# A change to a kernel

A Trainium2 kernel in Tile. Each change is traced through the code before it is run; then its result is given, and at the end why.

## The kernel

This version passes the check below. Parts that the changes do not touch are left out, as marked.

~~~python
import math
from contextlib import ExitStack, contextmanager
import concourse.bass as bass
import concourse.tile as tile
from concourse import mybir
from concourse._compat import with_exitstack
from concourse.bass import ds, ts
from concourse.masks import make_identity
F32 = mybir.dt.float32
F32R = mybir.dt.float32r
AF = mybir.ActivationFunctionType
ALU = mybir.AluOpType
AX = mybir.AxisListType
PSUM = bass.MemoryType.PSUM
DRAM = bass.MemoryType.DRAM
TWO_PI_1 = 6.28125
TWO_PI_2 = math.floor((2 * math.pi - TWO_PI_1) * 2**20) / 2**20
TWO_PI_3 = 2 * math.pi - TWO_PI_1 - TWO_PI_2
ROUND = 1.5 * 2**23
@with_exitstack
def kernel_body(
    ctx: ExitStack,
# ... lines 23 to 51 left out
):
    nc = tc.nc
    P = 128
    N, C, S = x.shape
    CR = w1T.shape[1]
    NT = S // P
    IC = 512
    NIC = S // IC
    NP = NT // 2
    H, D = 16, 8
    NPAIR = H // 2
    QB = 2 * IC
    NQB = S // QB
    QT = QB // P
    NF = f1T.shape[1] // P
    TG = 4
    NTG = NT // TG
    SC = IC // N
    const = ctx.enter_context(tc.tile_pool(name="const", bufs=1))
    small = ctx.enter_context(tc.tile_pool(name="small", bufs=2))
    once = ctx.enter_context(tc.tile_pool(name="once", bufs=1))
    stats = ctx.enter_context(tc.tile_pool(name="stats", bufs=4))
    by_channel = ctx.enter_context(tc.tile_pool(name="by_channel", bufs=1))
    dram = ctx.enter_context(tc.tile_pool(name="dram", bufs=1, space=DRAM))
    here = {}
    @contextmanager
    def stage(name, sides={}, others={}, **pools):
        before = dict(here)
        with ExitStack() as stack:
            for kind, (shape, bufs) in pools.items():
                space = PSUM if kind.startswith("ps_") else bass.MemoryType.SB
                pool = stack.enter_context(
                    tc.tile_pool(
# ... lines 85 to 96 left out
    def get(kind, name):
        if callable(here[kind]):
            return here[kind](name)
        pool, shape = here[kind]
        return pool.tile(shape, F32, tag=kind, name=name)
    def big_tile(name):
        return get("big", name)
    def mid_tile(name):
        return get("mid", name)
    def half_tile(name):
        return get("half", name)
    def pair_psum(name):
        return get("ps_pair", name)
    def one_psum(name):
        return get("ps_one", name)
    GAP = 12 * IC
    BIG, MID, HALF, ONE = (P, S), (P, 2, IC), (P, IC), (P, IC)
    def load(ap, name, shape=None):
        t = const.tile(list(shape or ap.shape), F32, tag=name, name=name)
        nc.gpsimd.dma_start(out=t, in_=ap)
        return t
    def load_row(ap, name):
        return load(ap.partition_broadcast(P), name, (P, ap.shape[-1]))
    def load_twice(ap, name, axis):
        shape = list(ap.shape)
        shape[axis] *= 2
        t = const.tile(shape, F32, tag=name, name=name)
        for i in range(2):
            part = t[:, ts(i, CR)] if axis else t[ts(i, CR), :]
            nc.gpsimd.dma_start(out=part, in_=ap)
        return t
# ... lines 128 to 131 left out
    ba_row = const.tile([33, P], F32, tag="ba_row", name="ba_row")
# ... lines 133 to 137 left out
    for i, b in enumerate((b1_sb, b2_sb)):
        t = const.tile([P, 1], F32, tag=f"minus_b{i}", name=f"minus_b{i}")
# ... lines 140 to 143 left out
    f1_sb = const.tile([P, P], F32, tag="f1_sb", name="f1_sb")
    ry_sb = once.tile([P, 1], F32, tag="ry_sb", name="ry_sb")
# ... lines 146 to 156 left out
    ident = const.tile([P, P], F32, tag="ident", name="ident")
    make_identity(nc, ident)
    ones = const.tile([P, P], F32, tag="ones", name="ones")
    nc.vector.memset(ones, 1.0)
    half_pi = const.tile([P, 1], F32, tag="half_pi", name="half_pi")
    nc.vector.memset(half_pi, math.pi / 2)
    minus_half = const.tile([P, NT], F32, tag="minus_half", name="minus_half")
    nc.vector.memset(minus_half, -0.5)
    grp = const.tile([P, P // 4, 4], F32, tag="grp", name="grp")
# ... lines 166 to 177 left out
    V = D + 1
    t2_dram = dram.tile([N * P, S], F32, tag="t2", name="t2_dram")
    last_dram = dram.tile([N * P, S], F32, tag="last", name="last_dram")
    x0_dram = [dram.tile([P, S], F32, tag=f"x0_{i}", name=f"x0_dram{i}") for i in range(2)]
    x1_dram = [dram.tile([P, S], F32, tag=f"x1_{i}", name=f"x1_dram{i}") for i in range(2)]
    parts_dram = dram.tile([2 * P, S], F32, tag="parts", name="parts_dram")
    inverses = const.tile([P, N * NIC, TG], F32, tag="inverses", name="inverses")
    wx_stats = const.tile([P, N * NIC, 6], F32, tag="wx_stats", name="wx_stats")
    def rsqrt(var, eps, shape, name, pool=small):
        v = pool.tile(shape, F32, tag=f"var{shape[-1]}", name=f"v_{name}")
        nc.vector.tensor_scalar(v, var, eps, None, ALU.add)
        r = pool.tile(shape, F32, tag=f"rstd{shape[-1]}", name=f"r_{name}")
        nc.gpsimd.tensor_tensor(r, v, minus_half[: shape[0], : shape[1]], ALU.pow)
        return r
    def cos_steps(dst, arg, k, r):
        nc.vector.tensor_scalar(k, arg, 1.0 / (2 * math.pi), ROUND, ALU.mult, ALU.add)
        nc.vector.tensor_scalar(k, k, ROUND, None, ALU.subtract)
        nc.vector.scalar_tensor_tensor(r, k, -TWO_PI_1, arg, ALU.mult, ALU.add)
        yield
        nc.vector.scalar_tensor_tensor(r, k, -TWO_PI_2, r, ALU.mult, ALU.add)
        nc.vector.scalar_tensor_tensor(r, k, -TWO_PI_3, r, ALU.mult, ALU.add)
        yield
        nc.vector.scalar_tensor_tensor(r, r, -1.0, r, ALU.mult, ALU.max)
        yield
        nc.scalar.activation(dst, r, AF.Sin, bias=half_pi[: dst.shape[0]], scale=-1.0)
    def token_stats(src, n_tiles, eps, name):
        st = stats.tile([P, n_tiles, 6], F32, tag=f"st{n_tiles}", name=f"st_{name}")
        mv = stats.tile([P, n_tiles, 2], F32, tag=f"mv{n_tiles}", name=f"mv_{name}")
        for k in range(n_tiles):
            nc.vector.bn_stats(st[:, k, :], src[:, k, :])
            nc.vector.bn_aggr(mv[:, k, :], st[:, k, :])
        return mv, rsqrt(mv[:, :, 1], eps, [P, n_tiles], name, stats)
    def normalise(dst, src, mv, rstd, n_tiles):
        for k in range(n_tiles):
            nc.vector.tensor_scalar(
                dst[:, k, :], src[:, k, :], mv[:, k, 0:1], rstd[:, k : k + 1], ALU.subtract, ALU.mult
            )
    def normalise_act(dst, src, mv, rstd, n_tiles, name):
        less = stats.tile([P, n_tiles], F32, tag=f"less{n_tiles}", name=f"less_{name}")
        nc.vector.scalar_tensor_tensor(less, mv[:, :, 0], -1.0, rstd, ALU.mult, ALU.mult)
        for k in range(n_tiles):
            at = slice(k, k + 1)
            nc.scalar.activation(
                dst[:, k, :], src[:, k, :], AF.Identity, bias=less[:, at], scale=rstd[:, at]
            )
    def transposed(src, name, kind="ps_one"):
        pt = get(kind, name)
        for k in range(TG):
            nc.tensor.transpose(pt[:, ts(k, P)], src[:, k, :], ident)
        return pt
    def blocks(ap):
        return ap.rearrange("p (k e) -> p k e", e=P)
    def row4(bc):
        return bc.unsqueeze(1).broadcast_to([P, TG, P])
    ck = once.tile([P, 1], F32, tag="ck", name="ck")
    cr = once.tile([P, 1], F32, tag="cr", name="cr")
    cry = once.tile([P, 1], F32, tag="cry", name="cry")
    for _ in cos_steps(cry, ry_sb, ck, cr):
        pass
    nc.vector.tensor_scalar(f1_sb, f1_sb, cry, None, ALU.mult)
    def prelu(dst, src, plus, minus, bias, minus_slope):
        b0, b1 = bias
        nc.scalar.activation(plus, src, AF.Relu, bias=b0)
        nc.scalar.activation(minus, src, AF.Relu, bias=b1, scale=-1.0)
        nc.vector.scalar_tensor_tensor(dst, minus, minus_slope, plus, ALU.mult, ALU.add)
    def prelu_vector(dst, src, minus, minus_slope):
        nc.vector.tensor_scalar(minus, src, 0.0, minus_slope, ALU.min, ALU.mult)
        nc.vector.scalar_tensor_tensor(dst, src, 0.0, minus, ALU.max, ALU.subtract)
    def norm_stats(n, xs):
        st = once.tile([P, NIC, 6], F32, tag="gst", name=f"gst{n}")
# ... lines 248 to 250 left out
        mv = once.tile([P, 2], F32, tag="gmv", name=f"gmv{n}")
# ... lines 252 to 254 left out
        gm = once.tile([P, 1], F32, tag="gm", name=f"gm{n}")
        nc.vector.tensor_copy(gm, pg[:, 0:1])
        dm = once.tile([P, 1], F32, tag="dm", name=f"dm{n}")
        nc.vector.tensor_tensor(dm, mv[:, 0:1], gm, ALU.subtract)
        tv = once.tile([P, 1], F32, tag="tv", name=f"tv{n}")
# ... lines 260 to 310 left out
        state = {}
# ... lines 312 to 328 left out
                nc.vector.tensor_tensor(total, state["first"], p, ALU.add)
# ... lines 330 to 333 left out
        def weigh(ic, jp, p):
            if jp == 0:
                state["acc", ic] = get("ps_acc", f"acc{n}_{ic}")
            for j in range(2):
                nc.tensor.matmul(
                    state["acc", ic],
                    asmT[:, ts(2 * jp + j, P)],
                    p[:, j, :],
                    start=jp == 0 and j == 0,
                    stop=jp == NP - 1 and j == 1,
                )
        def take(ic):
            acc = state.pop(("acc", ic))
            state["sum", ic] = half_tile(f"taken{n}_{ic}")
            nc.scalar.copy(state["sum", ic], acc)
        before = []
# ... lines 350 to 360 left out
        for it in before:
# ... lines 362 to 364 left out
    def row_max(n, ic, e1, e2):
        maxima = once.tile([P, TG, 4], F32, tag="mx", name=f"mx{n}_{ic}")
        for it in range(TG):
# ... lines 368 to 378 left out
        nm = once.tile([P, TG], F32, tag="nm", name=f"nm{n}_{ic}")
# ... lines 380 to 386 left out
    def tokens(im, i, sums):
        n, q, cols = im["n"], im["q"], ts(i, IC)
        last = i == NTG - 1
# ... lines 390 to 394 left out
        total, taken = sums.pop(i), sums.pop(("sum", i))
        ps = get("ps_tok", f"sum{n}_{i}")[:, 0:P]
        tv = total.rearrange("p j (k c r) -> p j c k r", c=4, r=32)
# ... lines 398 to 407 left out
        by_token = once.tile([P, P], F32, tag="sums", name=f"sums{n}_{i}")
        nc.vector.transpose(by_token, ps)
        if n == "r":
            inv = stats.tile([P, TG], F32, tag="inverse", name=f"inv{n}_{i}")
# ... lines 412 to 441 left out
        for _ in range(3):
            next(steps)
            yield
        for _ in range(3 if i == NTG - 1 else 0):
# ... lines 446 to 452 left out
        for d in range(2, D):
            nc.vector.tensor_tensor(qv[:, :, d], qv[:, :, d - 1], c[:, :, d], ALU.mult)
            if d > 2:
                nc.gpsimd.tensor_tensor(qv[:, :, 0], qv[:, :, 0], c[:, :, d], ALU.mult)
            if d == 4:
                yield
        yield
        yield
        rows = parts_dram.rearrange("(h y d) s -> y h d s", y=2, d=D)
        pt = transposed(blocks(q[:, cols]), f"pq{n}_{i}", "ps_tok")
        high, low = get("thalf", f"high{n}_{i}"), get("thalf", f"low{n}_{i}")
        pv = pt.rearrange("p (a s c) -> p a s c", a=4, s=4)
# ... lines 465 to 467 left out
        nc.vector.tensor_tensor(lv, pv, hv, ALU.subtract)
        for y, part in enumerate((high, low)):
            nc.sync.dma_start(out=rows[y][:, :, cols], in_=part)
    def attention(n, q, xs, tail, upcoming):
        qb = blocks(q)
        fixed, _ = here["fixed"]
        behind = [[(b + 1 + i) % NQB for i in range(2 if b < NQB // 2 else 1)] for b in range(NQB)]
        met_by = [[b for b in range(NQB) if k in behind[b]] for k in range(NQB)]
        misc = get("ps_misc", f"misc{n}")
        turns = []
        q_aug, mirror = [], []
        def fixed_tiles():
            i = len(mirror)
            t = fixed.tile([P, NT * 2 * V + 32 - V], F32, tag=f"q_aug{i}", name=f"q_aug{n}_{i}")
            nc.gpsimd.memset(t, 1.0)
            q_aug.append(t)
            t = fixed.tile([P, QB // 32, 2, 32], F32, tag=f"mirror{i}", name=f"mirror{n}_{i}")
            nc.gpsimd.memset(t, 0.0)
            mirror.append(t)
        def prepare(pair):
            own = qb[:, :, ts(pair, 2 * D)].rearrange("p (k a) (h d) -> p a k h d", a=4, d=D)
            qa = q_aug[pair % 2]
            qv = qa[:, 0 : NT * 2 * V].rearrange("p (k s h e) -> p s k h e", s=4, h=2, e=V)
            def copy_q(k0, k1):
                for a in range(4):
                    for s in range(4):
                        nc.gpsimd.tensor_copy(
                            qv[ts(a, 32), s, k0:k1, :, 0:D], own[ts(s, 32), a, k0:k1]
                        )
            keys = [get("keys", f"keys{n}_{pair}_{b}") for b in range(NQB)]
            queries = [get("queries", f"queries{n}_{pair}_{b}") for b in range(NQB)]
            def load_queries(b):
                for h in range(2):
                    for x in range(2):
                        for y in range(2):
                            row = ((2 * pair + h) * 2 + y) * D
                            src = parts_dram[row : row + D, ts(2 * b + x, IC)]
                            nc.sync.dma_start(
                                out=queries[b][ds(64 * h + 32 * x + 16 * y, 16), :],
                                in_=src.unsqueeze(0).broadcast_to([2, D, IC]),
                            )
            def load_keys(b):
                for h in range(2):
                    row = (2 * pair + h) * 2 * D
                    src = parts_dram[row : row + 2 * D, ts(b, QB)]
                    nc.sync.dma_start(
                        out=keys[b][ts(h, 64), :], in_=src.unsqueeze(0).broadcast_to([4, 2 * D, QB])
                    )
            there = NQB if pair else NQB - 1
            load_keys(1)
            load_queries(0)
            for b in [0] + list(range(2, there)):
                load_keys(b)
            for b in range(1, there):
                load_queries(b)
            copy_q(0, NTG if pair else NTG - 1)
            def rest():
                if pair == 0:
                    copy_q(NTG - 1, NTG)
                    load_keys(NQB - 1)
                    load_queries(NQB - 1)
            later = get("later", f"later{n}_{pair}")
            denom = get("denom", f"denom{n}_{pair}")
            return (keys, queries, qa, later, denom), rest
        def mirror_weights(pair, b):
            w = mirror[(pair * NQB + b) % 2]
            wv = w.rearrange("p (s t) h m -> p s t h m", s=4)
            own = qb[:, ts(b, QT), ts(pair, 2 * D)].rearrange("p t (h d) -> p t h d", d=D)
            for a in range(4):
                for s in range(4):
                    nc.gpsimd.tensor_copy(wv[ts(a, 32), s, :, :, ts(a, D)], own[ts(s, 32)])
            return w
        pending = []
        def run_pending(turn, count):
            taken = 0
            if pending and pending[0][0] <= turn:
                steps = pending[0][1]
                while steps and taken < count:
                    steps.pop(0)()
                    taken += 1
                if not steps:
                    pending.pop(0)
            return taken
        flips, groups = [], []
        def run_flips(most):
            while most and flips:
                g, k, es = flips[0]
                if g >= 2 and groups[g - 2]["steps"]:
                    return
                group = groups[g]
                if k == 0:
                    group["e"] = [get("flipped", f"t{group['name']}_{h}") for h in range(2)]
                for h in range(2):
                    nc.vector.transpose(group["e"][h][:, k, :], es[h])
                if k == TG - 1:
                    pending.append((turn + 2, group["steps"], group["block"]))
                flips.pop(0)
                most -= 1
        def mirror_step(state, s):
            if s == 0:
                state["acc"] = misc[:, ts(len(turns) % 2, P)]
                turns.append(0)
            for h in range(2):
                for x in range(2):
                    nc.tensor.matmul(
                        state["acc"][ts(2 * h + x, 32), :],
                        state["w"][:, QT * (s // 4) + TG * x + s % 4, h, :],
                        state["e"][h][:, :, ds(IC * x + 32 * s, 32)],
                        start=s == 0,
                        stop=s == 15,
                        skip_group_check=True,
                    )
            if s == 15:
                dst = state["later"][:, ts(state["batch"], P)]
                if state["slot"] == 0:
                    nc.vector.tensor_copy(dst, state["acc"])
                else:
                    nc.vector.tensor_tensor(dst, dst, state["acc"], ALU.add)
        def weigh(it):
            if it["first"]:
                it["in"]["acc"] = get("ps_acc", "acc{}_{}_{}".format(n, *it["block"]))
            for h in range(2):
                for x in range(2):
                    nc.tensor.matmul(
                        it["in"]["acc"][ts(2 * h + x, 32), :],
                        it["qa"][:, ds((2 * it["jt"] + h) * V, 32)],
                        it["e"][h][:, ts(x, IC)],
                        start=it["first"],
                        stop=it["last"],
                        skip_group_check=True,
                    )
        def mirrored_sums(pair, b, denom):
            total = denom[:, 0, ts(b, QT), :]
            for slot in range(1, len(met_by[b])):
                by_key = small.tile([P, QT, 2], F32, tag="by_key", name=f"by_key{n}_{pair}_{b}")
                nc.gpsimd.tensor_tensor(by_key, total, denom[:, slot, ts(b, QT), :], ALU.add)
                total = by_key
            by_token = small.tile([P, QT, 2], F32, tag="by_token", name=f"by_token{n}_{pair}_{b}")
            src = total.rearrange("p (x s) h -> p s x h", s=4)
            dst = by_token.rearrange("p (x a) h -> p a x h", a=4)
            for a in range(4):
                for s in range(4):
                    nc.gpsimd.tensor_copy(dst[ts(s, 32), a], src[ts(a, 32), s])
            return by_token
        def finish(pair, b, block, later, denom):
            o = half_tile(f"o{n}_{pair}_{b}")
            nc.vector.transpose(o, block["acc"])
            tag = "own" if b else "own_0"
            own = once.tile([P, QT, 2, V], F32, tag=tag, name=f"own{n}_{pair}_{b}")
            ov = o.rearrange("p (s a m) -> p s a m", s=4, a=4)
            for h in range(2):
                for x in range(2):
                    for s in range(4):
                        nc.gpsimd.tensor_copy(
                            own[ts(s, 32), ts(x, 4), h, :], ov[ts(2 * h + x, 32), s, :, 0:V]
                        )
            def mirrored():
                while any(g["steps"] and g["block"] <= (pair, met_by[b][-1]) for g in groups):
                    run_flips(TG)
                    run_pending(turn + 2, 16)
                sums = mirrored_sums(pair, b, denom)
                turned = get("turned", f"turned{n}_{pair}_{b}")
                nc.vector.transpose(turned, later[:, ts(b, 2 * P)])
                tv = turned.rearrange("p (y k a d) -> p k y a d", y=2, k=4, a=4)
                other = get("turned", f"other{n}_{pair}_{b}")[:, 0 : QT * 2 * D]
                to = other.rearrange("p (y a h d) -> p h y a d", y=2, a=4, h=2)
                for x in range(2):
                    for h in range(2):
                        for k in range(4):
                            nc.gpsimd.tensor_copy(to[ts(k, 32), h], tv[ts(2 * h + x, 32), k])
                    at = other.rearrange("p (t h d) -> p t h d", h=2, d=D)
                    nc.gpsimd.tensor_tensor(own[:, :, :, 0:D], own[:, :, :, 0:D], at, ALU.add)
                nc.gpsimd.tensor_tensor(own[:, :, :, D], own[:, :, :, D], sums, ALU.add)
            def result():
                inv = small.tile([P, QT, 2], F32, tag="inv", name=f"inv{n}_{pair}_{b}")
                nc.vector.reciprocal(inv, own[:, :, :, D])
                nc.vector.tensor_tensor(
                    qb[:, ts(b, QT), ts(pair, 2 * D)].rearrange("p t (h d) -> p t h d", d=D),
                    own[:, :, :, 0:D],
                    inv.unsqueeze(3).broadcast_to([P, QT, 2, D]),
                    ALU.mult,
                )
            if b:
                ends.append((turn, mirrored))
                ends.append((turn + 6, result))
            else:
                first.extend([mirrored, result])
        def order(b):
            own = list(range(QT * b, QT * (b + 1)))
            rest = [jt for k in behind[b] for jt in range(QT * k, QT * (k + 1))]
            each = len(rest) // QT
            return [
                jt for k in range(QT) for jt in rest[each * k : each * (k + 1)] + own[k : k + 1]
            ]
        def exps(name, last):
            k = turn % 5 - 3
            if k < 0 or last or (k and tail):
                return [get("exps", f"e{name}_{h}") for h in range(2)]
            return [xs[:, ts(2 * k + h, QB)] for h in range(2)]
        waiting = []
        turn = 0
        credit = 0.0
        ends, first = [], []
        fixed_tiles()
        ready, rest = prepare(0)
        w = mirror_weights(0, 0)
        for pair in range(NPAIR):
            keys, queries, qa, later, denom = ready
            for b in range(NQB):
                block = {"acc": None}
                tiles = order(b)
                end_of_all = pair == NPAIR - 1 and b == NQB - 1
                coming = (pair, b + 1) if b < NQB - 1 else (pair + 1, 0)
                if coming[0] == NPAIR:
                    coming = None
                for at, jt in enumerate(tiles):
                    assert not (tail and jt // QT == NQB - 1)
                    name = f"{n}_{pair}_{b}_{jt}"
                    cols = ts(jt % QT, P)
                    off = jt // QT != b
                    slot = met_by[jt // QT].index(b) if off else None
                    ss = [pair_psum(f"s{name}_{h}") for h in range(2)]
                    for h in range(2):
                        for x in range(2):
                            r = ts(2 * h + x, 32)
                            nc.tensor.matmul(
                                ss[h][:, x, :],
                                keys[jt // QT].bitcast(F32R)[r, cols],
                                queries[b].bitcast(F32R)[r, :],
                                start=True,
                                stop=True,
                            )
                    es = exps(name, end_of_all and at >= 2)
                    for h in range(2):
                        nc.scalar.activation(
                            es[h],
                            ss[h].rearrange("p x c -> p (x c)"),
                            AF.Exp,
                            scale=1.0 / math.sqrt(D),
                            accum_out=denom[:, slot, jt, h : h + 1] if off else None,
                        )
                    rates = (2.9, 2.2) if len(behind[b]) == 2 else (2.2, 1.9)
                    credit = min(credit + rates[0 if off else 1], 4.0)
                    if at == 1:
                        credit = max(credit, 3.0)
                    if len(waiting) == 2:
                        it = waiting.pop(0)
                        weigh(it)
                        if it["last"]:
                            finish(*it["block"])
                    credit -= run_pending(turn, int(credit))
                    turn += 1
                    while ends and ends[0][0] < turn:
                        ends.pop(0)[1]()
                    if b == 0 and at == 10 and pair:
                        ends.append((turn, first.pop(0)))
                        ends.append((turn + 6, first.pop(0)))
                    if at == 6 and b == 1 and pair + 1 < NPAIR:
                        upcoming_pair = prepare(pair + 1)[0]
                    old = any(group["steps"] and group["block"] < (pair, b) for group in groups)
                    if at >= 10 and coming and not old:
                        if len(mirror) < 2:
                            fixed_tiles()
                        w_next = mirror_weights(*coming)
                        coming = None
                    if off:
                        if jt % TG == 0:
                            group = {
                                "name": name,
                                "w": w,
                                "slot": slot,
                                "batch": jt // TG,
                                "later": later,
                                "block": (pair, b),
                            }
                            group["steps"] = [
                                lambda g=group, s=s: mirror_step(g, s) for s in range(16)
                            ]
                            groups.append(group)
                        flips.append((len(groups) - 1, jt % TG, es))
                    if at:
                        run_flips(2)
                    if tail and turn > 2 and next(tail, tail) is tail:
                        tail = None
                        rest()
                    if end_of_all and (at == 2 or at >= QT):
                        next(upcoming, None)
                    fresh = {
                        "in": block,
                        "qa": qa,
                        "jt": jt,
                        "e": es,
                        "first": jt == tiles[0],
                        "last": jt == tiles[-1],
                        "block": (pair, b, block, later, denom),
                    }
                    waiting.append(fresh)
                assert not coming
                w = w_next
            if pair + 1 < NPAIR:
                ready = upcoming_pair
        for it in waiting:
            weigh(it)
        finish(*it["block"])
        while flips or pending:
            next(upcoming, None)
            run_flips(TG)
            run_pending(turn + 2, 16)
        for _ in upcoming:
            pass
        first[0]()
        ends.append((0, first[1]))
        for _, end in ends[:-2]:
            end()
        return [end for _, end in ends[-2:]]
    def feed_forward(im, i, t2_rows, last, final):
        n, cols = im["n"], ts(i, IC)
        def norm(dst, src, mv, rstd, name):
            if final:
                normalise_act(blocks(dst), blocks(src), mv, rstd, TG, f"{name}{n}_{i}")
            else:
                normalise(blocks(dst), blocks(src), mv, rstd, TG)
        x1 = get("x1", f"fx1_{n}_{i}")
        nc.sync.dma_start(out=x1, in_=im["x1"][:, cols])
        nc.gpsimd.tensor_tensor(blocks(x1), blocks(x1), row4(bc_bc), ALU.add)
        pt = transposed(blocks(im["q"][:, cols]), f"pc{n}_{i}")
        cT = get("fhalf", f"cT{n}_{i}")
        nc.scalar.copy(cT, pt)
# ... lines 796 to 810 left out
        z, zk, zr = (
            small.tile([P, TG, D], F32, tag=name, name=f"{name}{n}_{i}") for name in ("z", "zk", "zr")
# ... lines 813 to 816 left out
        for _ in range(3):
# ... lines 818 to 886 left out
    def token_products(n, i, tokens):
        pw = one_psum(f"pwx{n}_{i}")
        nc.tensor.matmul(pw, WT_sb, tokens, start=True, stop=True)
        nc.vector.bn_stats(wx_stats[:, n * NIC + i, :], pw)
    shift = const.tile([P, 1], F32, tag="shift", name="shift")
    WsT = const.tile([P, P], F32, tag="WsT", name="WsT")
    def fold_norm():
        bmv = once.tile([P, 2], F32, tag="bmv", name="bmv")
        nc.vector.bn_aggr(bmv, wx_stats)
        scale = once.tile([P, 1], F32, tag="scale", name="scale")
        nc.vector.tensor_tensor(scale, rsqrt(bmv[:, 1:2], 1e-5, [P, 1], "bn"), gamma_sb, ALU.mult)
        nc.vector.tensor_tensor(shift, bmv[:, 0:1], scale, ALU.mult)
        nc.vector.tensor_tensor(shift, beta_sb, shift, ALU.subtract)
        Ws = half_tile("Ws")[:, 0:P]
        nc.vector.tensor_scalar(Ws, W_sb, scale, None, ALU.mult)
        pw = one_psum("pws")
        nc.tensor.transpose(pw[:, 0:P], Ws, ident)
        nc.vector.tensor_copy(WsT, pw[:, 0:P])
    def load_x(n, rows):
        xs = by_channel.tile([P, S], F32, tag="xs", name=f"xs{n}")
        for i in range(4):
            nc.sync.dma_start(out=xs[:, ts(i, S // 4)], in_=x_rows[rows, ts(i, S // 4)])
        return xs
    def open_image(n, rows, side, xs, norm=None):
        stack = ExitStack()
        pool = stack.enter_context(tc.tile_pool(name=f"image{n}", bufs=1, side=side, reuse_waits="tile"))
        at = n % 2 if isinstance(n, int) else 0
        return {
# ... lines 915 to 917 left out
            "q": pool.tile([P, S], F32, tag="q", name=f"q{n}"),
# ... lines 919 to 924 left out
    C, L = 64, S // 64
    def feed_forwards(im, final=False):
        n, rows = im["n"], im["rows"]
        def last(n, i, pt):
            cols = ts(i, IC)
            dst = held["every"][:, n, cols] if final else get("fhalf", f"last{n}_{i}")
            if n == "r":
                nc.scalar.copy(dst, pt)
            else:
                nc.scalar.copy(
                    dst.rearrange("p (t c) -> p c t", t=L), pt.rearrange("p (c t) -> p c t", t=L)
                )
            if not final:
                nc.sync.dma_start(out=last_dram[rows, cols], in_=dst)
            return dst
        order = [(i + NTG // NQB) % NTG for i in range(NTG)]
        return [feed_forward(im, i, t2_dram[rows, :], last, final) for i in order]
    def step_first(queue):
        while queue:
            if next(queue[0], queue) is not queue:
                return True
            queue.pop(0)
        return False
    def in_steps(waiting, every, most):
        active, count = [], [0]
        def step():
            if waiting and len(active) < most and (count[0] % every == 0 or not active):
                active.append(waiting.pop(0))
            count[0] += 1
            for g in list(active):
                if next(g, active) is active:
                    active.remove(g)
            return bool(waiting or active)
        return step
    def first_stage(im, before):
        n = im["n"]
        ffn = dict(x1=(HALF, 2), fhalf=(HALF, 6), hT=(MID, 2))
        sums = dict(sums=(MID, 2), half=(HALF, 2), thalf=(HALF, 6))
        rest = dict(e=(BIG, 2), big=(BIG, 1), mid=(MID, 5))
        pools = {**ffn, "gap": ((P, GAP), 1), **rest, **sums}
        psum = dict(ps_acc=(ONE, 1), ps_pair=(MID, 2), ps_one=(ONE, 2), ps_tok=(ONE, 1))
        engines = {nc.tensor.engine, nc.scalar.engine, nc.vector.engine}
        with stage(f"conv{n}", **pools, **psum), tc.manual_schedule(engines=engines):
            nc.vector.memset(get("gap", f"gap{n}")[:, 0:1], 0.0)
            own, calls = [], [0]
            step_late = in_steps(feed_forwards(before) if before else [], 15, 2)
            def meanwhile(steps=1):
                calls[0] += 1
                if before and calls[0] in (10, 11):
                    before["left"].pop(0)()
                for _ in range(steps):
                    step_first(own)
                step_late()
            norm = im["norm"] or list(norm_stats(n, im["xs"]))[-1]
            layer0(
                n,
# ... lines 981 to 983 left out
                n == "r",
                lambda ic, sums: own.append(tokens(im, ic, sums)),
                meanwhile,
            )
            *own, tail = own
            for g in own:
                for _ in g:
                    pass
            while step_late():
                pass
            while not next(tail):
                pass
        return tail
    def second_stage(im, tail, upcoming):
        n = im["n"]
        pools = dict(
            queries=((P, IC), 6),
            keys=((P, QB), 6),
            fixed=((P,), 1),
            exps=((P, QB), 6),
            denom=((P, 2, NT, 2), 2),
            later=((P, NT * 32), 2),
            half=(HALF, 1),
            turned=((P, 2 * P), 2),
            flipped=((P, TG, QB), 4),
            ps_acc=(ONE, 1),
            ps_pair=(MID, 3),
            ps_misc=(ONE, 1),
        )
        sides = {"keys": "right"} if im["side"] == "left" else {}
        room = []
        def scratch(name):
            if not room:
                for k in range(2):
                    t = get("keys", f"room{n}_{k}")
                    room.extend(t[:, ts(j, IC)] for j in range(2))
                room.append(get("queries", f"room{n}_2"))
                room.extend(room[0:2])
            return room.pop(0)
        others = {"thalf": scratch, "ps_tok": lambda name: pair_psum(name)[:, 0, :]}
        with stage(f"attn{n}", sides, others, **pools):
            engines = {e.engine for e in (nc.tensor, nc.scalar, nc.vector, nc.gpsimd)}
            with tc.manual_schedule(engines=engines):
                im["left"] = attention(n, im["q"], im["xs"], tail, upcoming)
# ... lines 1028 to 1040 left out
    held = {}
    ends = ctx.enter_context(ExitStack())
    def hold_every():
        pool = ends.enter_context(tc.tile_pool(name="every", bufs=1))
        held["every"] = pool.tile([P, N, S], F32, tag="every", name="every")
        for n in range(N - 1):
            for i in range(2):
                cols = ts(i, S // 2)
                nc.scalar.dma_start(out=held["every"][:, n, cols], in_=last_dram[ts(n, P), cols])
    x_rows = x.rearrange("n c s -> (n c) s")
    t2_rows = [t2_dram[ts(n, P), :] for n in range(N)]
    before = None
    x_next = {"xs": load_x(0, ts(0, P))}
    def prepare_image(n):
        x_next.update(xs=load_x(n, ts(n, P)))
        yield
        for step in norm_stats(n, x_next["xs"]):
            x_next["norm"] = step
            yield
    for n in range(N):
        image = open_image(n, ts(n, P), "right" if n % 2 else "left", **x_next)
        tail = first_stage(image, before)
# ... lines 1063 to 1066 left out
        before = image
# ... lines 1068 to 1072 left out
    WARM, TOL = 16, 1e-6
    LEAST, MOST = 1e-25, 1e25
    every = held["every"]
    by_run = every.rearrange("p n (i t c) -> p n i t c", t=L, c=IC // L)
    least = const.tile([P, 1], F32, tag="least", name="least")
    bad = const.tile([1, 2], F32, tag="bad", name="bad")
    bad_int = const.tile([1, 1], mybir.dt.int32, tag="bad_int", name="bad_int")
    NS = 2
    NN = N // NS
    with stage("runs", t2=((P, 2 * IC), 4 * N), half=(HALF, 2 * NS + 2), ps_one=(ONE, 2 * NS)):
# ... lines 1083 to 1092 left out
        def tokens_at(k, t):
            return by_run[:, ts(k, NN), :, t % L, :]
        def chunks(ap):
            return ap.rearrange("p n (i c) -> p n i c", c=IC // L)
        wx = {}
        def begin(k, t):
            wx[k] = one_psum(f"wx{k}_{t + WARM}")[:, 0 : NN * C]
            out_k = wx[k].rearrange("p (n i c) -> p n i c", n=NN, c=IC // L)
            nc.tensor.matmul(
                out_k, WsT, tokens_at(k, t), start=True, stop=t == -WARM, skip_group_check=True
            )
        def add_tokens(t0, t1):
            for n, i, t2 in t2s:
                at = t2.rearrange("p (i c t) -> p i t c", i=2, t=L)[:, :, t0:t1]
                nc.vector.tensor_tensor(at, at, by_run[:, n, ts(i, 2), t0:t1], ALU.add)
# ... lines 1108 to 1129 left out
        in_range = small.tile([P, 1], F32, tag="in_range", name="in_range")
# ... lines 1131 to 1154 left out
    state = const.tile([P, N], F32, tag="state", name="state")
# ... lines 1156 to 1198 left out
def kernel(**inputs):
# ... lines 1200 to 1207 left out
    def column(name):
        return a[name].reshape(-1, 1)
    def row(name):
        return a[name].reshape(1, -1)
# ... lines 1212 to 1242 left out
    for name, v in laid:
        v = _np.ascontiguousarray(v)
        arrays[f"in_{name}_dram"] = v
        args.append(
            nc.dram_tensor(
# ... lines 1248 to 1250 left out
    args.append(nc.dram_tensor("out_0_dram", (n, c, h * w), F32, kind="ExternalOutput").ap())
# ... lines 1252 to 1256 left out
~~~

## The check

Each version is built for the chip and then run in the instruction-level simulator with its race detector on. The run must end, and the outputs must be finite and agree with the reference within bounds. A version can fail by a data race, a semaphore race, a deadlock, NaN or inf, wrong values, a read of memory that it has not written, or a refusal by the build. The simulator fills memory that was never written with NaN and refuses most reads of bytes that still belong to an earlier tile. Tile gives a tile its slot at its first write; tiles of one tag take their slots in the order in which the code first writes them, while other ready work may be reordered; a deadlock over slots is found when the kernel is built. The race detector takes semaphore waits and drains, with what follows from them, as order. Queue order serves between TensorE's matmuls and transposes, except in the row-tile case below; on another engine it does not order a compute instruction's write after an earlier compute instruction's read, whatever the distance. It also counts as data races, when nothing orders them, two engines on one PSUM bank and 32-partition quadrant, reads included; two matmuls from different row tiles of one tiling mode into one bank and quadrant; and two Pool instructions in which different Q7 cores both read or both write the same 16 partitions, the cores being counted from each operand's start partition. A wait on an engine's compute instruction covers its earlier compute instructions. Most reads of SBUF or PSUM bytes last written under another tensor's name are refused, padding included.

## Change 1, to the kernel above

~~~diff
--- before.py
+++ after.py
@@ -471,8 +471,7 @@
     def attention(n, q, xs, tail, upcoming):
         qb = blocks(q)
         fixed, _ = here["fixed"]
-        behind = [[(b + 1 + i) % NQB for i in range(2 if b < NQB // 2 else 1)] for b in range(NQB)]
-        met_by = [[b for b in range(NQB) if k in behind[b]] for k in range(NQB)]
+        met_by = [sorted((k - i) % NQB for i in range(3)) for k in range(NQB)]
         misc = get("ps_misc", f"misc{n}")
         turns = []
         q_aug, mirror = [], []
@@ -527,6 +526,7 @@
                     load_keys(NQB - 1)
                     load_queries(NQB - 1)
             later = get("later", f"later{n}_{pair}")
+            nc.gpsimd.memset(later, 0.0)
             denom = get("denom", f"denom{n}_{pair}")
             return (keys, queries, qa, later, denom), rest
         def mirror_weights(pair, b):
@@ -570,7 +570,7 @@
             for h in range(2):
                 for x in range(2):
                     nc.tensor.matmul(
-                        state["acc"][ts(2 * h + x, 32), :],
+                        state["acc"][ts(2 * x + h, 32), :],
                         state["w"][:, QT * (s // 4) + TG * x + s % 4, h, :],
                         state["e"][h][:, :, ds(IC * x + 32 * s, 32)],
                         start=s == 0,
@@ -578,11 +578,11 @@
                         skip_group_check=True,
                     )
             if s == 15:
-                dst = state["later"][:, ts(state["batch"], P)]
-                if state["slot"] == 0:
-                    nc.vector.tensor_copy(dst, state["acc"])
-                else:
-                    nc.vector.tensor_tensor(dst, dst, state["acc"], ALU.add)
+                whole = state["batch"][0] == state["batch"][1]
+                for x in range(1 if whole else 2):
+                    rows = slice(0, P) if whole else ts(x, P // 2)
+                    dst = state["later"][rows, ts(state["batch"][x], P)]
+                    nc.vector.tensor_tensor(dst, dst, state["acc"][rows, :], ALU.add)
         def weigh(it):
             if it["first"]:
                 it["in"]["acc"] = get("ps_acc", "acc{}_{}_{}".format(n, *it["block"]))
@@ -590,18 +590,22 @@
                 for x in range(2):
                     nc.tensor.matmul(
                         it["in"]["acc"][ts(2 * h + x, 32), :],
-                        it["qa"][:, ds((2 * it["jt"] + h) * V, 32)],
+                        it["qa"][:, ds((2 * it["tiles"][x] + h) * V, 32)],
                         it["e"][h][:, ts(x, IC)],
                         start=it["first"],
                         stop=it["last"],
                         skip_group_check=True,
                     )
+        def third_sum(b):
+            return 2 * NT + (b - NQB // 2) * TG
         def mirrored_sums(pair, b, denom):
-            total = denom[:, 0, ts(b, QT), :]
-            for slot in range(1, len(met_by[b])):
-                by_key = small.tile([P, QT, 2], F32, tag="by_key", name=f"by_key{n}_{pair}_{b}")
-                nc.gpsimd.tensor_tensor(by_key, total, denom[:, slot, ts(b, QT), :], ALU.add)
-                total = by_key
+            total = small.tile([P, QT, 2], F32, tag="by_key", name=f"by_key{n}_{pair}_{b}")
+            nc.gpsimd.tensor_tensor(
+                total, denom[:, ts(b, QT), :], denom[:, ds(NT + b * QT, QT), :], ALU.add
+            )
+            if b >= NQB // 2:
+                odd = total[:, TG:QT, :]
+                nc.gpsimd.tensor_tensor(odd, odd, denom[:, ds(third_sum(b), TG), :], ALU.add)
             by_token = small.tile([P, QT, 2], F32, tag="by_token", name=f"by_token{n}_{pair}_{b}")
             src = total.rearrange("p (x s) h -> p s x h", s=4)
             dst = by_token.rearrange("p (x a) h -> p a x h", a=4)
@@ -612,7 +616,7 @@
         def finish(pair, b, block, later, denom):
             o = half_tile(f"o{n}_{pair}_{b}")
             nc.vector.transpose(o, block["acc"])
-            tag = "own" if b else "own_0"
+            tag = f"own{b}" if b < 2 else "own"
             own = once.tile([P, QT, 2, V], F32, tag=tag, name=f"own{n}_{pair}_{b}")
             ov = o.rearrange("p (s a m) -> p s a m", s=4, a=4)
             for h in range(2):
@@ -621,20 +625,26 @@
                         nc.gpsimd.tensor_copy(
                             own[ts(s, 32), ts(x, 4), h, :], ov[ts(2 * h + x, 32), s, :, 0:V]
                         )
-            def mirrored():
+            def mirrored(room=None):
                 while any(g["steps"] and g["block"] <= (pair, met_by[b][-1]) for g in groups):
                     run_flips(TG)
                     run_pending(turn + 2, 16)
                 sums = mirrored_sums(pair, b, denom)
-                turned = get("turned", f"turned{n}_{pair}_{b}")
+                if room is None:
+                    turned = get("turned", f"turned{n}_{pair}_{b}")
+                else:
+                    turned = room[:, 0 : 2 * P]
                 nc.vector.transpose(turned, later[:, ts(b, 2 * P)])
                 tv = turned.rearrange("p (y k a d) -> p k y a d", y=2, k=4, a=4)
-                other = get("turned", f"other{n}_{pair}_{b}")[:, 0 : QT * 2 * D]
+                if room is None:
+                    other = get("other", f"other{n}_{pair}_{b}")
+                else:
+                    other = room[:, ds(2 * P, QT * 2 * D)]
                 to = other.rearrange("p (y a h d) -> p h y a d", y=2, a=4, h=2)
                 for x in range(2):
                     for h in range(2):
                         for k in range(4):
-                            nc.gpsimd.tensor_copy(to[ts(k, 32), h], tv[ts(2 * h + x, 32), k])
+                            nc.gpsimd.tensor_copy(to[ts(k, 32), h], tv[ts(2 * x + h, 32), k])
                     at = other.rearrange("p (t h d) -> p t h d", h=2, d=D)
                     nc.gpsimd.tensor_tensor(own[:, :, :, 0:D], own[:, :, :, 0:D], at, ALU.add)
                 nc.gpsimd.tensor_tensor(own[:, :, :, D], own[:, :, :, D], sums, ALU.add)
@@ -647,18 +657,29 @@
                     inv.unsqueeze(3).broadcast_to([P, QT, 2, D]),
                     ALU.mult,
                 )
-            if b:
-                ends.append((turn, mirrored))
-                ends.append((turn + 6, result))
+            if b == 2:
+                ends.append((turn + 8, mirrored))
+                ends.append((turn + 12, result))
+            elif b > 2:
+                late[0:0] = [mirrored, result]
             else:
-                first.extend([mirrored, result])
+                late.extend([mirrored, result])
         def order(b):
-            own = list(range(QT * b, QT * (b + 1)))
-            rest = [jt for k in behind[b] for jt in range(QT * k, QT * (k + 1))]
-            each = len(rest) // QT
-            return [
-                jt for k in range(QT) for jt in rest[each * k : each * (k + 1)] + own[k : k + 1]
+            own = [(QT * b + k, QT * b + TG + k) for k in range(TG)]
+            halves = [(v, v) for v in range(2 * b + 2, 2 * b + (5 if b < NQB // 2 else 4))]
+            halves.insert(2, (2 * b + 1, 2 * b + (5 if b < NQB // 2 else 4)))
+            rest = [
+                tuple(v % (2 * NQB) * TG + k for v in vs) for vs in halves for k in range(TG)
             ]
+            each = len(rest) // TG
+            return [u for k in range(TG) for u in rest[each * k : each * (k + 1)] + own[k : k + 1]]
+        def sums_at(b, jt):
+            behind = (jt // QT - b) % NQB
+            if behind < 2:
+                return (1 - behind) * NT + jt
+            if jt % QT < TG:
+                return NT + jt
+            return third_sum(jt // QT) + jt % TG
         def exps(name, last):
             k = turn % 5 - 3
             if k < 0 or last or (k and tail):
@@ -667,7 +688,7 @@
         waiting = []
         turn = 0
         credit = 0.0
-        ends, first = [], []
+        ends, late = [], []
         fixed_tiles()
         ready, rest = prepare(0)
         w = mirror_weights(0, 0)
@@ -680,33 +701,33 @@
                 coming = (pair, b + 1) if b < NQB - 1 else (pair + 1, 0)
                 if coming[0] == NPAIR:
                     coming = None
-                for at, jt in enumerate(tiles):
-                    assert not (tail and jt // QT == NQB - 1)
-                    name = f"{n}_{pair}_{b}_{jt}"
-                    cols = ts(jt % QT, P)
-                    off = jt // QT != b
-                    slot = met_by[jt // QT].index(b) if off else None
+                for at, unit in enumerate(tiles):
+                    assert not (tail and any(jt // QT == NQB - 1 for jt in unit))
+                    name = f"{n}_{pair}_{b}_{unit[0]}_{unit[1]}"
+                    off = unit[1] != unit[0] + TG or unit[0] // QT != b
                     ss = [pair_psum(f"s{name}_{h}") for h in range(2)]
                     for h in range(2):
                         for x in range(2):
                             r = ts(2 * h + x, 32)
                             nc.tensor.matmul(
                                 ss[h][:, x, :],
-                                keys[jt // QT].bitcast(F32R)[r, cols],
+                                keys[unit[x] // QT].bitcast(F32R)[r, ts(unit[x] % QT, P)],
                                 queries[b].bitcast(F32R)[r, :],
                                 start=True,
                                 stop=True,
                             )
                     es = exps(name, end_of_all and at >= 2)
+                    split = off and unit[0] != unit[1]
                     for h in range(2):
-                        nc.scalar.activation(
-                            es[h],
-                            ss[h].rearrange("p x c -> p (x c)"),
-                            AF.Exp,
-                            scale=1.0 / math.sqrt(D),
-                            accum_out=denom[:, slot, jt, h : h + 1] if off else None,
-                        )
-                    rates = (2.9, 2.2) if len(behind[b]) == 2 else (2.2, 1.9)
+                        for x in range(2 if split else 1):
+                            nc.scalar.activation(
+                                es[h][:, ts(x, IC)] if split else es[h],
+                                ss[h][:, x, :] if split else ss[h].rearrange("p x c -> p (x c)"),
+                                AF.Exp,
+                                scale=1.0 / math.sqrt(D),
+                                accum_out=denom[:, sums_at(b, unit[x]), h : h + 1] if off else None,
+                            )
+                    rates = (3.35, 2.6) if b < NQB // 2 else (3.15, 2.55)
                     credit = min(credit + rates[0 if off else 1], 4.0)
                     if at == 1:
                         credit = max(credit, 3.0)
@@ -719,9 +740,9 @@
                     turn += 1
                     while ends and ends[0][0] < turn:
                         ends.pop(0)[1]()
-                    if b == 0 and at == 10 and pair:
-                        ends.append((turn, first.pop(0)))
-                        ends.append((turn + 6, first.pop(0)))
+                    if b == 0 and pair and at in (7, 12, 17):
+                        ends.append((turn, late.pop(0)))
+                        ends.append((turn + 5, late.pop(0)))
                     if at == 6 and b == 1 and pair + 1 < NPAIR:
                         upcoming_pair = prepare(pair + 1)[0]
                     old = any(group["steps"] and group["block"] < (pair, b) for group in groups)
@@ -731,12 +752,11 @@
                         w_next = mirror_weights(*coming)
                         coming = None
                     if off:
-                        if jt % TG == 0:
+                        if unit[0] % TG == 0:
                             group = {
                                 "name": name,
                                 "w": w,
-                                "slot": slot,
-                                "batch": jt // TG,
+                                "batch": [jt // TG for jt in unit],
                                 "later": later,
                                 "block": (pair, b),
                             }
@@ -744,7 +764,7 @@
                                 lambda g=group, s=s: mirror_step(g, s) for s in range(16)
                             ]
                             groups.append(group)
-                        flips.append((len(groups) - 1, jt % TG, es))
+                        flips.append((len(groups) - 1, unit[0] % TG, es))
                     if at:
                         run_flips(2)
                     if tail and turn > 2 and next(tail, tail) is tail:
@@ -755,10 +775,10 @@
                     fresh = {
                         "in": block,
                         "qa": qa,
-                        "jt": jt,
+                        "tiles": unit,
                         "e": es,
-                        "first": jt == tiles[0],
-                        "last": jt == tiles[-1],
+                        "first": unit == tiles[0],
+                        "last": unit == tiles[-1],
                         "block": (pair, b, block, later, denom),
                     }
                     waiting.append(fresh)
@@ -775,11 +795,12 @@
             run_pending(turn + 2, 16)
         for _ in upcoming:
             pass
-        first[0]()
-        ends.append((0, first[1]))
-        for _, end in ends[:-2]:
+        for _, end in ends:
             end()
-        return [end for _, end in ends[-2:]]
+        rooms = (None, half_tile(f"room0_{n}"), get("later", f"room1_{n}"))
+        for mirrored, room in zip(late[0::2], rooms):
+            mirrored(room)
+        return late[1::2]
     def feed_forward(im, i, t2_rows, last, final):
         n, cols = im["n"], ts(i, IC)
         def norm(dst, src, mv, rstd, name):
@@ -937,7 +958,7 @@
             if not final:
                 nc.sync.dma_start(out=last_dram[rows, cols], in_=dst)
             return dst
-        order = [(i + NTG // NQB) % NTG for i in range(NTG)]
+        order = [(i + 2 * NTG // NQB) % NTG for i in range(NTG)]
         return [feed_forward(im, i, t2_dram[rows, :], last, final) for i in order]
     def step_first(queue):
         while queue:
@@ -970,7 +991,7 @@
             step_late = in_steps(feed_forwards(before) if before else [], 15, 2)
             def meanwhile(steps=1):
                 calls[0] += 1
-                if before and calls[0] in (10, 11):
+                if before and calls[0] in (10, 14, 18):
                     before["left"].pop(0)()
                 for _ in range(steps):
                     step_first(own)
@@ -999,12 +1020,13 @@
         pools = dict(
             queries=((P, IC), 6),
             keys=((P, QB), 6),
+            denom=((P, 2 * NT + NQB // 2 * TG, 2), 2),
+            later=((P, NT * 32), 2),
+            half=(HALF, 1),
+            turned=((P, 2 * P), 1),
+            other=((P, QT * 2 * D), 1),
             fixed=((P,), 1),
             exps=((P, QB), 6),
-            denom=((P, 2, NT, 2), 2),
-            later=((P, NT * 32), 2),
-            half=(HALF, 1),
-            turned=((P, 2 * P), 2),
             flipped=((P, TG, QB), 4),
             ps_acc=(ONE, 1),
             ps_pair=(MID, 3),
~~~

### Trace

1. Hunks in order.
- `met_by`: `behind` is dropped; each entry becomes a sorted list of three query blocks.
- `later` gets a Pool memset in `prepare`.
- `mirror_step`: PSUM rows go from `2h+x` to `2x+h`; the drain becomes an add into one or two row ranges of `later`.
- `weigh`: the key tile is chosen per x.
- `third_sum`, `mirrored_sums`: flat `denom` of `2*NT + NQB//2*TG` rows.
- `finish`: tags `own0`, `own1`, `own`; `mirrored(room=None)`; `turned` and `other` become separate tags; `late` replaces `first`.
- `order`, `sums_at`: units are pairs of key tiles.
- Main loop: split exps, new rates, late work at 7, 12, 17, batch lists.
- Tail: rooms in `half` and `later`, three results left over.
- Feed-forward order shifts by 4; `left` pops at 10, 14, 18; pools are reordered.

2. Sizes. S is not printed. The code fits S=4096: NT=32, NQB=4, QT=8, TG=4, NTG=8, NPAIR=8. A half means 4 tiles; there are 8 halves.

3. Coverage of `order`. For b=0, `halves` is (2,2),(3,3),(1,5),(4,4). Query half 0 meets 2,3,1,4; query half 1 meets 2,3,5,4; own gives 0-0 and 1-1. For b=1: (4,4),(5,5),(3,7),(6,6). For b=2: (6,6),(7,7),(5,0). For b=3: (0,0),(1,1),(7,2). Distances 1, 2 and 3 occur once for every query half, and distance 4 only for query halves 0 to 3. Each unordered pair is therefore met exactly once. Blocks have 20, 20, 16 and 16 units. `off` is false only for own units; the split tuples differ by 16 or -20, never by TG.

4. Are all `denom` rows written once, and before being read? Behind 1 writes row jt for both halves. Behind 0 writes 32+jt for odd halves only; behind 2 writes 32+jt for even halves. Half 2b+5 goes to 64..67 (key block 2) or 68..71 (key block 3). The total is 72, which matches the pool shape. `mirrored_sums` reads rows b*8.. and 32+b*8.., plus `third_sum` for b>=2 on `total[:, 4:8]`. Block 2 needs writers b=0, 1, 2 and is read in b=3. Blocks 0, 1 and 3 are read in the next pair or after the loop. No row is read unwritten.

5. Mirror rows. With x outermost, x=0 lies in partitions 0-63 and x=1 in 64-127, so `ts(x, P // 2)` picks both heads. The readback `tv[ts(2 * x + h, 32), k]` agrees. The add has one PSUM input and one SBUF input at the same start partition, which the Trainium skill's PSUM page permits. Columns `batch[x]` hold halves, and `ts(b, 2 * P)` reads halves 2b and 2b+1. The adds start from the memset's zero.

6. Is the `later` memset safe? `prepare(pair+1)` runs at b=1, at=6 and takes the slot of pair-1. Late entries are [m3,r3,m0,r0,m1,r1]. Appended at 7, 12, 17, they run with m3 at 8, r3 and m0 at 13, r0 and m1 at 18, r1 at b=1, at=3. All reads of the old tile are written before the memset, and Vector's adds depend on the memset.

7. `own` tags. `own0`: r0 at 18, next write at b=1, at=1. `own1`: r1 at b=1, at=3, next write at b=2, at=1. `own`: b=2 is written at b=3, at=1, with mirrored at 9 and result at 13; b=3 is written in the next pair at 1 and finished at 13. No tile is overwritten while another closure still needs it.

8. Does pacing break `assert not coming` or let an exp tile be overwritten before its flip? In b=0, groups become ready at 6, 11, 16, 21. Credit 4,3,3,3,3 gives 16 steps in five turns. In b=2 the previous group ends at 6, so `old` is clear by at=10. In b=3: G1 ends at 1, G2 at 6, H0 runs 7 to 12. H2's first tile, from at=10, is blocked by `groups[g - 2]["steps"]` until 12.
In the last block every unit from at=2 takes `exps`, six buffers or three turns, so at=13 reuses the buffers of at=10. The flip is written at 12, after `run_pending` empties H0. It fits with nothing to spare. Ordinary blocks reuse `xs` after five turns, against a worst delay of two.

9. Correction for rounding in step 8: 0.45+2.55 may fall below 3 and take two steps. Following that in b=2, G0 ends at 12 instead of 11, G1 then gets 4,3,2,3,4 and still ends at b=3, at=1 with credit 0. G2 from at=2 then takes 3,2,3,3,4, which is 15 by at=6, and ends at 7. H1's first tile at at=5 would flip at 7, before at=8 reuses its buffer. H0 then starts at 8 with credit near 4: 4,3,3,2,3 and a remainder, so 12 gives 15 or 16 depending on fractions. The cap at 7 leaves 3 or more credit, so 8 takes 4, 9 takes 3, 10 takes 3, 11 takes 2, 12 takes 3 or 4. If one step remained, the flip would come after at=13's write. This needs the low rounding. It stays a narrow risk.

10. Keys. Pair p+1 writes keys 1, 0, 2, 3 into six buffers. Two are spare and the rest wait for old keys whose last uses lie in b=2 and b=3, none of which needs a later sync DMA. Block 3 keys are first used at b=1, at=10, turn 30; `tail` advances one step per turn from turn 3. The part of `tokens` printed has few yields, the rest is left out.

11. Rooms. `room0` needs 384 of 512 columns, `room1` 384 of 1024. Pool's writes into `other` follow the `copy` reads of `turned`, whose transpose waited for the slot. Order against the earlier Pool memset on other cores follows through Vector's accesses and the release.

12. `left` now has three results. Order 4,5,6,7,0,1,2,3 puts block 2 first (finished), then 3, 0, 1, popped at calls 10, 14, 18 before `step_late()`. The last image's handling is in lines left out.

13. Space: attention changes by -512+128+576 = +192 bytes; other stages by +576. The total cannot be formed. Split exps have legal [P,512] PSUM inputs and [P,1] accumulators.

14. Forecast: no certain fault appears. The riskiest access is the last block's exp buffer reuse at at=13, closed by `run_flips(2)` at at=12 once H0's steps are spent; a slot deadlock there is the leading alternative. A pass is expected.

Verdict before the run: it passes the check (chance of passing: 77 in 100).

### Result

The version deadlocked.

~~~text
DeadlockException: Deadlock detected!
Tile xs1_20888 (needed by I-20889, InstDMACopy from kernel.py::929) is waiting for a slot of tag 'xs' of pool 'by_channel' (bufs=1); all of that tag's slots are held by xs0_182.
Tile e0_1_2_19_23_0_6284 (needed by I-6286, InstActivation from kernel.py::723) is waiting for a slot of tag 'exps' of pool 'attn0_exps' (bufs=6); all of that tag's slots are held by e0_1_2_20_0_0_6127, e0_1_2_20_0_1_6128, e0_1_2_22_2_0_6228, e0_1_2_22_2_1_6229, e0_1_2_23_3_0_6256, e0_1_2_23_3_1_6257.
Tile s0_1_3_0_0_1_6301 (needed by I-6304, InstMatmult from kernel.py::712) is waiting for a slot of tag 'ps_pair' of pool 'attn0_ps_pair' (bufs=3); all of that tag's slots are held by s0_1_2_19_23_0_6278, s0_1_2_19_23_1_6279, s0_1_3_0_0_0_6300.
Tile keys0_2_3_5388 (needed by I-5407, InstDMACopy from kernel.py::512) is waiting for a slot of tag 'keys' of pool 'attn0_keys' (bufs=6); all of that tag's slots are held by keys0_1_0_3005, keys0_1_1_3006, keys0_1_3_3008, keys0_2_0_5385, keys0_2_1_5386, keys0_2_2_5387.
Tile queries0_3_1_7815 (needed by I-7834, InstDMACopy from kernel.py::504) is waiting for a slot of tag 'queries' of pool 'attn0_queries' (bufs=6); all of that tag's slots are held by queries0_1_3_3012, queries0_2_0_5389, queries0_2_1_5390, queries0_2_2_5391, queries0_2_3_5392, queries0_3_0_7814.
If the tiles on a line above must be live at the same time, raise bufs= for their tag or give some of them another tag.
  line 1274, in kernel: with _tile.TileContext(nc) as tc:
~~~

## Trying a fix

The exp of unit (19,23), pair 1, block 2, at=15, needs a slot of the six `exps`, held by the units of at 10, 13 and 14. Their flips wait in `run_flips` for `groups[g - 2]["steps"]`. The new `rates` leave no slack: 16*3.35+4*2.6=64 and 12*3.15+4*2.55=48 equal the demand. Sums such as 0.45+2.55 round below 3, a group's last step spends a whole turn, and the cap of 4.0 drops the rest. Recounted, (6,6) of block 1 ends at at=10, not 6; (24..27) then takes 4,3,3,3,2 and its last step falls behind block 3's first scores. Those need `ps_pair`, held for the stuck exp: a cycle. Steps 8 and 9 missed this carried lag. A repair must finish a group before the next is ready; the rates do that without more memory.

~~~diff
--- before.py
+++ after.py
@@ -728,5 +728,5 @@
                                 accum_out=denom[:, sums_at(b, unit[x]), h : h + 1] if off else None,
                             )
-                    rates = (3.35, 2.6) if b < NQB // 2 else (3.15, 2.55)
+                    rates = (4.0, 4.0)
                     credit = min(credit + rates[0 if off else 1], 4.0)
                     if at == 1:
~~~

Every turn then has exactly four credits, so a group of 16 steps ends in four turns, while groups become ready at least five apart. In blocks 2 and 3 the group ready at 7 ends at 10, before that turn's `run_flips`, so no flip is held back, the last block included. No buffer is added, and the rounding is gone. What remains is a fault this deadlock hid, such as the late closures, the rooms, or left-out lines on space and `left`. Chance of passing: 77 in 100.

The patched version passed the check.

The pass confirms that starved mirror steps held the flips. The patch cures the fault; it changes only the pacing, and was not run on a chip. It gives up the split between `off` and own units in the pacing. "A repair must finish a group before the next is ready" is too strong: it is enough that the flip, with the mirror steps it waits for, can run before the exp that reuses its slot. More `exps` buffers alone would not be enough: the `xs` slices come round after five turns whatever `bufs=` is.

## Why change 1 failed

The check's slot rule decides: tiles of one tag are first written in code order, so each slot's last reader must be able to run before the next writer. Here that reader also needs a `flipped` tile, which the delayed mirror matmuls free. Before the change, groups of blocks 0 and 1 came six units apart and those of blocks 2 and 3 eight, so lag had more room. The old rates also only matched the demand in blocks 0 and 1 (16*2.9+8*2.2=64), and blocks 2 and 3 earned 32.8 against 32, so zero slack alone does not decide; how late a flip may come does.

On a chip. The build stops while the instructions are being ordered, so no program exists and nothing reaches a chip.

The trace in hindsight. Step 8 did not carry the backlog from one pair into the next, and closed with "Ordinary blocks reuse `xs` after five turns, against a worst delay of two". Three turns in five use the `exps` pool, whose slots also come round after five turns, and the flip of unit 10 in pair 1, block 2 came later than that. Comparing steps owed with credit earned per block would have shown zero slack.

Step 9 saw the rounding, but its lap is miscounted. Recounted for pair 0, block 2's second group has 15 steps at block 3's unit 1, because 0.85+3.15 also falls below 4. It ends at 2, the third runs 3 to 8, and H0 runs 9 to 14, not 8 to 12. In the last block such a lap would miss step 8's own deadline of 12, so "a narrow risk" was wrong. Step 14 named the mechanism but placed it in the last block alone.

To carry over. When a change alters the rates of a credit-paced queue, or the units that feed one, whose progress frees tile slots, compare credit earned with steps owed per block, and carry the cap, truncation and leftover backlog through several blocks and into the next pair.
